# A change to a kernel

A Trainium2 kernel in raw Bass. Each change is traced through the code before it is run; then its result is given, and at the end why.

## The inputs

The reference program's inputs, by name, type and shape:

~~~text
x: float32 [12500, 128]
src: int32 [212500]
dst: int32 [212500]
edge_type_9: int32 [212500]
L0_gnn_W_msg: float32 [128, 128]
L0_gnn_b_msg: float32 [128]
L0_gnn_W_ih: float32 [384, 128]
L0_gnn_W_hh: float32 [384, 128]
L0_gnn_b_ih: float32 [384]
L0_gnn_b_hh: float32 [384]
L1_gnn_W_msg: float32 [128, 128]
L1_gnn_b_msg: float32 [128]
L1_gnn_edge_embed: float32 [9, 128]
L1_gnn_W_ih: float32 [384, 128]
L1_gnn_W_hh: float32 [384, 128]
L1_gnn_b_ih: float32 [384]
L1_gnn_b_hh: float32 [384]
~~~

## The kernel

This version passes the check below. Parts that the changes do not touch are left out, as marked.

~~~python
from contextlib import ExitStack
import concourse.bass as bass
from concourse import mybir
ALU = mybir.AluOpType
ACT = mybir.ActivationFunctionType
AX = mybir.AxisListType
F32 = mybir.dt.float32
F16 = mybir.dt.float16
F8 = mybir.dt.float8e4
I32 = mybir.dt.int32
U32 = mybir.dt.uint32
NODES = 12500
EDGES = 212500
H = 128
TYPES = 9
TC = 12
NT = 125
NTILES = NODES // NT
WT = 4
WN = NT * WT
WINDOWS = NODES // WN
EC = 125
CHUNKS = EDGES // EC
STEPS = 5
EPS = 1e-5
FAR = 1 << 20
def general_path(nc, x, src, dst, etype, W0, W1, b0, b1, bm0, bm1, emb, out):
    with ExitStack() as ctx:
        def sb(name, shape, dt=F32):
            return ctx.enter_context(nc.sbuf_tensor(name, shape, dt))
        def psum(name, shape, dt=F32):
            return ctx.enter_context(nc.psum_tensor(name, shape, dt))
        def sem(name):
            return ctx.enter_context(nc.semaphore(name))
        rows = nc.dram_tensor("state", [NODES, H], F32, kind="Internal").ap()
        sums = nc.dram_tensor("edge_sums", [NODES, H + TC], F32, kind="Internal").ap()
# ... lines 37 to 54 left out
        same = sb("same", [EC, EC])
# ... lines 56 to 65 left out
        agg = sb("agg", [H, WN])
        r_g = sb("r_g", [H, WN])
        z_g = sb("z_g", [H, WN])
        n_g = sb("n_g", [H, WN])
        t_g = sb("t_g", [H, WN])
        d_g = sb("d_g", [H, WN])
# ... lines 72 to 79 left out
        banks = [psum(f"bank{i}", [128, 512]) for i in range(8)]
# ... lines 81 to 84 left out
        def w_ih(layer, gate):
            return w_sb[:, layer, H * (1 + gate):H * (2 + gate)]
        def w_hh(layer, gate):
            return w_sb[:, layer, H * (4 + gate):H * (5 + gate)]
# ... lines 89 to 105 left out
            def _(pool):
                pool.memset(emb_sb[:, :, :], 0.0).then_inc(emb_zero, 1)
                pool.iota(iota_i[:, :], [[1, 128]], base=0, channel_multiplier=-1).then_inc(consts, 1)
# ... lines 109 to 128 left out
            def _(pool):
                pool.iota(iota_i[0:EC, 0:TC], [[1, TC]], base=0, channel_multiplier=0).then_inc(iota_ready, 1)
            @block.vector
            def _(dve):
                dve.wait_ge(iota_ready, 1)
                dve.tensor_copy(iota_t[:, :], iota_i[0:EC, 0:TC]).then_inc(vc, 1)
                dve.wait_ge(vc, 8)
        def take(eng, sem, n=1):
            eng.wait_ge(sem, n)
            eng.sem_inc(sem, -n)
# ... lines 139 to 146 left out
                def _(sp):
                    by_tile = sums.rearrange("(a p) f -> a p f", p=NT)
                    with sp.Fori(0, NTILES // 4) as a:
                        for t in range(4):
                            sp.dma_start(by_tile[a * 4 + t], zeros[:, :]).then_inc(zeroed, 16)
                        take(sp, zeroed, 64)
                    sp.sem_inc(sums_clear, 1)
# ... lines 154 to 198 left out
                def _(pe):
                    with pe.Fori(0, CHUNKS):
                        take(pe, idx_pe)
                        pe.transpose(banks[0][0:EC, 0:EC], out_f[:, 0:1].to_broadcast([EC, EC]), ident[0:EC, 0:EC]).then_inc(bcast, 1)
                        take(pe, same_ready)
                        pe.matmul(banks[1][0:EC, 0:H + TC], same[:, :], msg[:, :], start=True, stop=True).then_inc(sel_done, 1)
# ... lines 205 to 308 left out
P = 128
# ... lines 310 to 317 left out
JOB_COLS = -(-BLOCKS // P)
EXTRA = JOB_COLS
JC = JOB_COLS + 1
WJ = NTILES + WT
TILE = 512
class Fast:
    pass
def take(eng, sem, n=1):
    eng.wait_ge(sem, n)
    eng.sem_inc(sem, -n)
def find_jobs(nc, f, src, dst, etype):
    with ExitStack() as ctx:
        def sb(name, shape, dt=F32):
            return ctx.enter_context(nc.sbuf_tensor(name, shape, dt))
        def sem(name):
            return ctx.enter_context(nc.semaphore(name))
        banks = [ctx.enter_context(nc.psum_tensor(f"sort_bank{i}", [P, 512], F32)) for i in range(8)]
        bufs = [sb("keys_a", [P, COLS]), sb("keys_b", [P, COLS])]
        making = ExitStack()
        def made(name, dt=F32):
            return making.enter_context(nc.sbuf_tensor(name, [EC, CHUNKS], dt))
# ... lines 339 to 342 left out
        raw = [made(n, I32) for n in ("raw_from", "raw_to", "raw_kind")]
        fl = [made(f"fl{i}") for i in range(8)]
        integer, low = made("integer", I32), made("low", I32)
        keys_d = nc.dram_tensor("sorted_keys", [ROWS + 1, P], F32, kind="Internal").ap()
        firsts_d = nc.dram_tensor("first_keys", [ROWS], F32, kind="Internal").ap()
        edges_in, own, sign_ready = sem("edges_in"), sem("own"), sem("sign_ready")
        to_pe, on_psum, off_psum = sem("to_pe"), sem("on_psum"), sem("off_psum")
        own_n = 0
        key_u = bufs[0][:, :].bitcast(U32)
        with nc.Block() as block:
            @block.sync
            def _(sp):
                for t, d in zip(raw, (dst, src, etype)):
                    sp.dma_start(t[:, :], d).then_inc(edges_in, 16)
                sp.wait_ge(edges_in, 48)
            @block.gpsimd
# ... lines 359 to 364 stand in the diff
                def step(ins):
                    nonlocal n
                    n += 1
                    ins.then_inc(own, 1)
                    dve.wait_ge(own, n)
                def floor_div(out, x, d):
                    step(dve.tensor_scalar(fl[6][:, :], x, 0.5, 1.0 / d, ALU.add, ALU.mult))
# ... lines 372 to 374 left out
                    step(dve.tensor_tensor(out, out, fl[7][:, :], ALU.subtract))
                frm, to, kind, tile, window, tmp = (t[:, :] for t in fl[0:6])
# ... lines 377 to 404 left out
        NAT = COLS.bit_length() - 1
# ... lines 406 to 408 left out
        def pairs(buf, j, cols=slice(0, COLS)):
# ... lines 410 to 475 left out
            def _(pe):
                for turn, cur in enumerate(sources()):
                    for b in range(4):
                        pe.wait_ge(to_pe, turn * 4 + b + 1)
                        for i in range(4 * b, 4 * b + 4):
                            ins = pe.transpose(banks[b][:, (i % 4) * P:(i % 4 + 1) * P], bufs[cur][:, i * P:(i + 1) * P], f.ident[:, :])
                        ins.then_inc(on_psum, 1)
            @block.scalar
            def _(act):
                for turn, cur in enumerate(sources()):
                    for b in range(4):
                        act.wait_ge(on_psum, turn * 4 + b + 1)
                        act.copy(bufs[1 - cur][:, b * BANK:(b + 1) * BANK], banks[b][:, :]).then_inc(off_psum, 1)
# ... lines 489 to 498 left out
def cut_jobs(nc, f, sem, sb, banks):
# ... lines 500 to 516 left out
    sums = sb("sums", [P, 2])
    bad = sb("bad", [1, 2])
    stored, firsts_in, shifted_in = sem("stored_keys"), sem("firsts_in"), sem("shifted_in")
    iota_in, rows_ready, rows_in, rows2_in = sem("iota_in"), sem("rows_ready"), sem("rows_in"), sem("rows2_in")
    own, fields, turned, moved, total = sem("own2"), sem("fields"), sem("turned2"), sem("moved"), sem("total")
    field_used = sem("field_used")
    n_pads = KEYS - EDGES
    with nc.Block() as block:
# ... lines 525 to 622 left out
        def _(pe):
            m = 0
            for i in range(3):
                pe.wait_ge(fields, i + 1)
                for c0 in range(0, JC, 4):
                    if m >= 7:
                        pe.wait_ge(moved, m - 6)
                    for c in range(c0, min(c0 + 4, JC)):
                        ins = pe.transpose(banks[m % 7][:, (c - c0) * P:(c - c0 + 1) * P], field[:, c, :], f.ident[:, :])
                    ins.then_inc(turned, 1)
                    m += 1
            pe.matmul(banks[7][0:1, 0:2], f.ones[:, 0:1], sums[:, :], start=True, stop=True).then_inc(total, 1)
        @block.scalar
        def _(act):
            m = 0
            for i, out in enumerate((f.job_from, f.job_to, f.job_kind)):
                for c0 in range(0, JC, 4):
                    width = (min(c0 + 4, JC) - c0) * P
                    act.wait_ge(turned, m + 1)
                    act.activation(out[:, c0 * P:c0 * P + width], banks[m % 7][:, 0:width], ACT.Copy,
                                   bias=-1.0 if i == 0 else 0.0).then_inc(moved, 1)
                    m += 1
                    if m % -(-JC // 4) == 0:
                        act.wait_ge(moved, m)
                        act.sem_inc(field_used, 1)
GROUP = WT
GROUPS = NTILES // GROUP
LOAD = 10
LOADS = NTILES // LOAD
# ... lines 652 to 762 stand in the diff
def network(nc, f, x, xT, out):
    with ExitStack() as ctx:
        def sb(name, shape, dt=F32):
# ... lines 766 to 775 stand in the diff
        res, rows = sb("res_win", [NT, WT, H]), sb("rows_win", [NT, WT, H])
        stats, mv = sb("stats_win", [NT, WT, 6]), sb("mv_win", [NT, WT, 2])
        var, std, rstd = (sb(n + "_win", [NT, WT]) for n in ("var", "std", "rstd"))
        (h_in, res_in, sums_done, high_out, agg_ready, gates_done, rz_ready, pre_n, n_ready, new_ready, back_done,
         var_ready, std_ready, rows_ready, yT_done, yT_ready, msg_done, msg_ready, high_ready, rest_ready, state_out,
         rows_out, own) = (sem(n) for n in
            ("h_in", "res_in", "sums_done", "high_out", "agg_ready", "gates_done", "rz_ready", "pre_n", "n_ready", "new_ready",
             "back_done", "var_ready", "std_ready", "rows_ready", "yT_done", "yT_ready", "msg_done", "msg_ready", "high_ready",
             "rest_ready", "state_out", "rows_out", "own"))
        load_free = [sem(f"load_free{i}") for i in range(SLOTS)]
        load_in = [sem(f"load_in{i}") for i in range(SLOTS)]
        state_d = nc.dram_tensor("state_T", [H, NODES], F32, kind="Internal").ap()
        rows_d = nc.dram_tensor("normed_rows", [NODES, H], F32, kind="Internal").ap()
        def window(a, w):
            return a[:, bass.ds(w * WN, WN)]
        def pe_messages(pe, Lm, of):
            for t in range(WT):
                ins = pe.matmul(msg_ps[0:NT, t * H:(t + 1) * H], of[:, t * NT:(t + 1) * NT], f.w[:, Lm, 0:H], start=True, stop=True)
            ins.then_inc(msg_done, 1)
        def by_tile(ps):
            return ps[0:NT, :].rearrange("p (t f) -> p t f", t=WT)
        def dve_messages(dve, Lm, to, w):
            take(dve, msg_done)
            dve.drain()
            dve.tensor_tensor(msg[:, :, :], by_tile(msg_ps), f.b_msg[0:NT, Lm, :].unsqueeze(1).to_broadcast([NT, WT, H]), ALU.add).then_inc(msg_ready, 1)
            take(dve, high_ready)
            dve.tensor_tensor(rest[:, :, :], msg[:, :, :], to[0:NT, bass.ds(w * WT, WT), 0, :], ALU.subtract).then_inc(rest_ready, 1)
        def act_messages(act, to, w, then=None):
            take(act, msg_ready)
            act.copy(to[0:NT, bass.ds(w * WT, WT), 0, :], msg[:, :, :]).then_inc(high_ready, 1)
            if then:
# ... lines 807 to 837 stand in the diff
                ins = pe.transpose(bank[0:NT, t * H:(t + 1) * H], new[:, t * NT:(t + 1) * NT], f.ident[:, :])
            ins.then_inc(back_done, 1)
        def dve_moments(dve, bank):
            take(dve, back_done)
            take(dve, res_in, 16)
            dve.tensor_tensor(msg[:, :, :], res[:, :, :], by_tile(bank), ALU.add).then_inc(own, 1)
            take(dve, own)
            for t in range(WT):
                last = dve.bn_stats(stats[:, t, :], msg[:, t, :])
            last.then_inc(own, 1)
            take(dve, own)
            for t in range(WT):
                last = dve.bn_aggr(mv[:, t, :], stats[:, t, :])
            last.then_inc(own, 1)
            take(dve, own)
            dve.tensor_scalar(var[:, :], mv[:, :, 1], EPS, None, ALU.add).then_inc(var_ready, 1)
        def dve_normed(dve):
            take(dve, std_ready)
            dve.reciprocal(rstd[:, :], std[:, :]).then_inc(own, 1)
            take(dve, own)
            for t in range(WT):
                last = dve.tensor_scalar(rows[:, t, :], msg[:, t, :], mv[:, t, 0:1], rstd[:, t:t + 1], ALU.subtract, ALU.mult)
            last.then_inc(rows_ready, 1)
# ... lines 861 to 863 left out
        def act_sums(act, parity):
            take(act, sums_done)
            act.copy(high[:, :], sums_ps[parity][0][:, 0:WN]).then_inc(high_out, 1)
        def dve_sums(dve, parity):
            take(dve, high_out)
            dve.scalar_tensor_tensor(out=agg[:, :], in0=sums_ps[parity][1][:, 0:WN], scalar=1.0 / LOW, in1=high[:, :],
                                     op0=ALU.mult, op1=ALU.add).then_inc(agg_ready, 1)
        def first_messages():
            with nc.Block() as block:
                @block.sync
                def _(sp):
                    sp.dma_start(state_d, xT).then_inc(state_out, 16)
                    with sp.Fori(0, WINDOWS) as w:
                        take(sp, state_free)
                        sp.dma_start(h[:, :], window(xT, w)).then_inc(h_in, 16)
                @block.tensor
                def _(pe):
                    with pe.Fori(0, WINDOWS):
                        take(pe, h_in, 16)
                        pe_messages(pe, 0, h)
                @block.vector
                def _(dve):
                    dve.sem_inc(state_free, 1)
                    with dve.Fori(0, WINDOWS) as w:
                        dve_messages(dve, 0, msgs[0], w)
                        dve.sem_inc(state_free, 1)
                @block.scalar
                def _(act):
                    with act.Fori(0, WINDOWS) as w:
                        act_messages(act, msgs[0], w)
            with nc.Block() as block:
                @block.sync
                def _(sp):
                    take(sp, state_free)
                    take(sp, state_out, 16)
        state_free = sem("state_free")
        def advance(now, after_it, norm):
            Lm = 1 if norm else 0
            with nc.Block() as block:
# ... lines 903 to 952 left out
                    def load_state(w):
                        act.dma_start(h[:, :], window(state_d, w)).then_inc(h_in, 16)
                        if norm:
                            act.dma_start(res[:, :, :], windows_of(x)[w]).then_inc(res_in, 16)
                    def post(w, last=False):
                        def move():
                            act.dma_start(window(state_d, w), new[:, :]).then_inc(state_out, 16)
                            if norm:
                                act.dma_start(windows_of(rows_d)[w], rows[:, :, :]).then_inc(rows_out, 16)
                            if not last:
                                load_state(w + 1)
# ... lines 964 to 976 left out
                def _(dve):
                    def post(w):
                        dve.drain()
                        dve_gates(dve, 0)
                        if norm:
                            dve_moments(dve, gates_ps[2])
                            dve_normed(dve)
                            take(dve, yT_done)
                            dve.tensor_copy(new[:, :], turn_ps[:, 0:WN]).then_inc(yT_ready, 1)
                        dve_messages(dve, Lm, msgs[after_it], w)
                        take(dve, state_out, 16)
                        if norm:
                            take(dve, rows_out, 16)
                    dve_sums(dve, 0)
                    with dve.Fori(0, WINDOWS // 2) as pair:
                        post(pair * 2)
                        dve_sums(dve, 1)
# ... lines 994 to 1009 stand in the diff
        kind_sums, kindT = sb("kind_sums", [NT, GROUP, TC]), sb("kindT", [TC, WN])
        agg_msgs = sb("agg_msgs", [H, WN])
        tile_done, tile_out = [sem("tile_done_act"), sem("tile_done_dve")], [sem("tile_out_act"), sem("tile_out_dve")]
# ... lines 1013 to 1019 stand in the diff
            def _(sp):
                by_node = f.tiles_d.rearrange("w p c -> p w c")
# ... lines 1022 to 1028 stand in the diff
            @block.tensor
            def _(pe):
                def transpose_tile(k):
                    w, a = divmod(k, WT)
                    if k % (PART * WT) == 0:
                        take(pe, load_in[w // PART], 16)
                    if k >= 2:
                        take(pe, tile_out[k % 2])
                    for g in range(GROUP):
                        counts = strips[w // PART][0:NT, w % PART, g, :].bitcast(F8)[:, a * NT:(a + 1) * NT]
                        ins = pe.matmul(turn[k % 2][0:NT, g * NT:(g + 1) * NT], counts, ident16[:, :], start=True, stop=True)
                    ins.then_inc(tile_done[k % 2], 1)
                def products(k):
                    for half, ps in enumerate((high_ps, low_ps)):
                        ins = pe.matmul(ps[:, 0:WN], msgs[1][0:NT, k, half, :], turned[k % 4][:, :], start=k == 0, stop=k == NTILES - 1)
                    return ins
                def after(k):
                    if k == KINDS_TURN:
                        take(pe, kinds_ready)
                        for g in range(GROUP):
                            ins = pe.transpose(gates_ps[0][0:TC, g * NT:(g + 1) * NT], kind_sums[:, g, :], f.ident[0:NT, 0:NT])
                        ins.then_inc(kindT_done, 1)
                    if k == EMBED:
                        take(pe, kindT_ready)
                        pe.matmul(gates_ps[1][:, 0:WN], f.emb[:, :], kindT[:, :], start=True, stop=True).then_inc(embed_done, 1)
# ... lines 1054 to 1058 left out
                def window_sums(first):
# ... lines 1060 to 1079 left out
            def _(act):
                def load_state(v):
                    act.dma_start(h[:, :], window(state_d, v)).then_inc(h_in, 16)
                    act.dma_start(res[:, :, :], windows_of(rows_d)[v]).then_inc(res_in, 16)
                def after(k, v, last=False):
# ... lines 1085 to 1088 left out
                    if k == GATES + 10:
                        take(act, pre_n)
                        act.activation(n_g[:, :], t_g[:, :], ACT.Tanh, bias=f.b[:, L, 3:4]).then_inc(n_ready, 1)
# ... lines 1092 to 1098 left out
                def tiles(v=None):
                    for k in range(0, NTILES, 2):
                        take(act, tile_done[0])
                        act.copy(turned[k % 4][:, :], turn[0][0:NT, 0:WN]).then_inc(tile_out[0], 1)
                        if v is not None:
                            after(k, v)
                    act_sums(act, 0)
                load_state(0)
                tiles()
                with act.Fori(1, WINDOWS) as v:
                    tiles(v - 1)
                for k in range(0, NTILES, 2):
                    after(k, WINDOWS - 1, True)
            @block.vector
            def _(dve):
                def after(k):
                    if k == KINDS_TURN + 3:
                        take(dve, kindT_done)
                        dve.tensor_copy(kindT[:, :], gates_ps[0][0:TC, 0:WN]).then_inc(kindT_ready, 1)
                    if k == EMBED + 3:
                        take(dve, embed_done)
# ... lines 1120 to 1136 stand in the diff
                        dve_normed(dve)
                def sum_kinds():
                    dve.drain()
                    dve.tensor_reduce(kind_sums[:, :, :], kinds[:, :, :, :].rearrange("p w g t -> p g t w"), AX.X, ALU.add).then_inc(kinds_ready, 1)
                def tiles(post):
                    if post:
                        sum_kinds()
                    for k in range(1, NTILES, 2):
                        take(dve, tile_done[1])
                        dve.tensor_copy(turned[k % 4][:, :], turn[1][0:NT, 0:WN]).then_inc(tile_out[1], 1)
                        if (k + 1) % (PART * WT) == 0:
                            i = k // (PART * WT)
                            dve.drain()
                            dve.tensor_copy(kinds[:, i * PART:(i + 1) * PART, :, :],
                                            strips[i][0:NT, :, :, :].bitcast(F8)[:, :, :, WN:TILE]).then_inc(load_free[i], 1)
                        if post:
                            after(k)
# ... lines 1154 to 1156 left out
                    dve.scalar_tensor_tensor(out=agg_msgs[:, :], in0=low_ps[:, 0:WN], scalar=1.0 / LOW, in1=high[:, :],
                                             op0=ALU.mult, op1=ALU.add).then_inc(agg_ready, 1)
                dve.tensor_copy(ident16[:, :], f.ident[0:NT, 0:NT]).then_inc(ident_ready, 1)
                for free in load_free:
                    dve.sem_inc(free, 1)
# ... lines 1162 to 1168 left out
def gnn_kernel(nc, x, xT, src, dst, etype, W0, W1, b0, b1, bm0, bm1, emb, out):
    with ExitStack() as ctx:
        f = Fast()
        def sb(name, shape, dt=F32):
            return ctx.enter_context(nc.sbuf_tensor(name, shape, dt))
        def sem(name):
            return ctx.enter_context(nc.semaphore(name))
        f.ident, f.zeros, f.ones = sb("f_ident", [P, P]), sb("f_zeros", [1, P]), sb("f_ones", [P, 1])
        f.general = sb("general", [1, 1], I32)
        f.tiles_d = nc.dram_tensor("adjacency", [WINDOWS, P, NTILES * WORDS], U32, kind="Internal").ap()
        f.w, f.b = sb("f_w", [H, 2, 7 * H]), sb("f_b", [H, 2, 7])
        f.b_msg, f.emb = sb("f_b_msg", [P, 2, H]), sb("f_emb", [TC, H])
        f.w_ih = lambda layer, gate: f.w[:, layer, H * (1 + gate):H * (2 + gate)]
        f.w_hh = lambda layer, gate: f.w[:, layer, H * (4 + gate):H * (5 + gate)]
        diff = sb("f_diff", [P, P], I32)
        diff_ready, zeroed, weights_in, made = sem("diff_ready"), sem("emb_zeroed"), sem("weights_in"), sem("made")
        with nc.Block() as block:
            @block.sync
            def _(sp):
                for i, (W, b, bm) in enumerate(((W0, b0, bm0), (W1, b1, bm1))):
                    sp.dma_start(f.w[:, i, :], W).then_inc(weights_in, 16)
                    sp.dma_start(f.b[:, i, :], b).then_inc(weights_in, 16)
                    sp.dma_start(f.b_msg[:, i, :], bm.to_broadcast([P, H])).then_inc(weights_in, 16)
# ... lines 1192 to 1195 left out
            def _(pool):
                pool.memset(f.emb[:, :], 0.0).then_inc(zeroed, 1)
                pool.iota(diff[:, :], [[1, P]], base=0, channel_multiplier=-1).then_inc(diff_ready, 1)
            @block.vector
            def _(dve):
                dve.memset(f.zeros[:, :], 0.0)
                dve.memset(f.ones[:, :], 1.0)
                dve.wait_ge(diff_ready, 1)
                dve.tensor_scalar(f.ident[:, :], diff[:, :], 0.0, None, ALU.is_equal).then_inc(made, 1)
# ... lines 1205 to 1220 stand in the diff
    import numpy as np
    import concourse.bacc as bacc
    from concourse import mybir
    from concourse.bass_utils import run_bass_kernel_spmd
    def weights(msg, ih, hh):
        return np.concatenate([np.asarray(a).T for a in (msg, ih, hh)], axis=1)
# ... lines 1227 to 1249 left out
~~~

## The check

Each version is built for the chip and then run in the instruction-level simulator with its race detector on. The run must end, and the outputs must be finite and agree with the reference within bounds. A version can fail by a data race, a semaphore race, a deadlock, NaN or inf, wrong values, a read of memory that it has not written, or a refusal by the build. The simulator fills memory that was never written with NaN and refuses most reads of bytes that still belong to an earlier tile. The race detector takes semaphore waits and drains, with what follows from them, as order. Queue order serves between TensorE's matmuls and transposes, except in the row-tile case below; on another engine it does not order a compute instruction's write after an earlier compute instruction's read, whatever the distance. It also counts as data races, when nothing orders them, two engines on one PSUM bank and 32-partition quadrant, reads included; two matmuls from different row tiles of one tiling mode into one bank and quadrant; and two Pool instructions in which different Q7 cores both read or both write the same 16 partitions, the cores being counted from each operand's start partition. A wait on an engine's compute instruction covers its earlier compute instructions. Most reads of SBUF or PSUM bytes last written under another tensor's name are refused, padding included.

## Change 1, to the kernel above

~~~diff
--- before.py
+++ after.py
@@ -359,6 +359,8 @@
             def _(pool):
                 pool.iota(lane[:, :], [[1, 1]], base=0, channel_multiplier=1).then_inc(sign_ready, 1)
                 pool.memset(bufs[0][:, :].bitcast(I32), PAD_CODE << CODE_SHIFT).then_inc(sign_ready, 1)
+                pool.wait_ge(sign_ready, 2)
+                pool.memset(f.msgs0[96:P, :, :, :], 0.0)
             @block.vector
             def _(dve):
                 n = 0
@@ -652,111 +654,6 @@
 SLOTS = 5
 BATCH = 8
 WORDS = TILE // 4
-def build(nc, f):
-    with ExitStack() as ctx:
-        def sb(name, shape, dt=F32):
-            return ctx.enter_context(nc.sbuf_tensor(name, shape, dt))
-        def sem(name):
-            return ctx.enter_context(nc.semaphore(name))
-        pair = [ctx.enter_context(nc.psum_tensor(f"tile_pair{i}", [P, 2, TILE], F32)) for i in range(2)]
-        col_i = sb("col_i", [P, TILE], I32)
-        col = sb("col", [P, TILE], F16)
-        col_b = sb("col_b", [P, P, BATCH], F16)
-        from_w, to_w, kind_w = (sb(n, [P, WJ], F16) for n in ("from_w", "to_w", "kind_w"))
-        to_f = sb("to_f", [P, WJ])
-        hot_from = [sb(f"hot_from{i}", [P, P, BATCH], F16) for i in range(3)]
-        hot_kind = [sb(f"hot_kind{i}", [P, BATCH, TC], F16) for i in range(3)]
-        hot_to = [sb(f"hot_to{i}", [P, WN], F16) for i in range(BATCH)]
-        strip = [sb(f"strip{i}", [P, GROUP * WORDS], U32) for i in range(SLOTS)]
-        iota_in, col_ready, own = sem("build_iota"), sem("col_ready"), sem("build_own")
-        hot_ready, hot_free = sem("hot_ready"), sem("hot_free")
-        pair_ready, pair_free = sem("pair_ready"), [sem("pair_free0"), sem("pair_free1")]
-        strip_ready, strip_free = sem("strip_ready"), sem("strip_free")
-        strip_out = [sem(f"strip_out{i}") for i in range(SLOTS)]
-        jobs = [(i, c) for i in range(WT) for c in (i, WT + i)] + [(i, WT + i) for i in range(WT, NTILES)]
-        batches = WJ // BATCH
-        ring = [b % 2 for b in range(batches - 1)] + [2]
-        with nc.Block() as block:
-            @block.gpsimd
-            def _(pool):
-                pool.iota(col_i[:, :], [[1, TILE]], base=0, channel_multiplier=0).then_inc(iota_in, 1)
-            @block.vector
-            def _(dve):
-                take(dve, iota_in)
-                dve.tensor_copy(col[:, :], col_i[:, :])
-                dve.tensor_copy(col_b[:, :, :], col_i[:, 0:P].unsqueeze(2).to_broadcast([P, P, BATCH])).then_inc(own, 1)
-                take(dve, own)
-                dve.sem_inc(hot_free, BATCH - 1)
-                with dve.Fori(0, WINDOWS) as w:
-                    dve.drain()
-                    for out, jobs_of in ((from_w, f.job_from), (kind_w, f.job_kind), (to_f, f.job_to)):
-                        dve.tensor_copy(out[:, 0:WT], jobs_of[:, bass.ds(w * WT + EXTRA * P, WT)])
-                        last = dve.tensor_copy(out[:, WT:WJ], jobs_of[:, bass.ds(w * NTILES, NTILES)])
-                    last.then_inc(own, 1)
-                    take(dve, own)
-                    for n, (_, c) in enumerate(jobs):
-                        b, i = divmod(n, BATCH)
-                        if i == 0:
-                            cols = slice(b * BATCH, (b + 1) * BATCH)
-                            dve.tensor_tensor(hot_from[ring[b]][:, :, :], col_b[:, :, :],
-                                              from_w[:, cols].unsqueeze(1).to_broadcast([P, P, BATCH]), ALU.is_equal)
-                            dve.tensor_tensor(hot_kind[ring[b]][:, :, :], col[:, 0:TC].unsqueeze(1).to_broadcast([P, BATCH, TC]),
-                                              kind_w[:, cols].unsqueeze(2).to_broadcast([P, BATCH, TC]), ALU.is_equal)
-                        take(dve, hot_free)
-                        dve.tensor_scalar(hot_to[i][:, :], col[:, 0:WN], to_f[:, c:c + 1], None, ALU.is_equal).then_inc(hot_ready, 1)
-                take(dve, hot_free, BATCH - 1)
-            @block.tensor
-            def _(pe):
-                with pe.Fori(0, WINDOWS):
-                    for n, (slot, c) in enumerate(jobs):
-                        b, i = divmod(c, BATCH)
-                        half = slot // 2 % 2
-                        out = pair[half][:, slot % 2, :]
-                        start = n == 0 or jobs[n - 1][0] != slot
-                        stop = n == WJ - 1 or jobs[n + 1][0] != slot
-                        if start and slot % 2 == 0:
-                            take(pe, pair_free[half])
-                        take(pe, hot_ready)
-                        lhs = hot_from[ring[b]][:, :, i]
-                        pe.matmul(out[:, WN:TILE], lhs, hot_kind[ring[b]][:, i, :], start=start, stop=stop,
-                                  skip_group_check=True).then_inc(hot_free, 1)
-                        ins = pe.matmul(out[:, 0:WN], lhs, hot_to[n % BATCH][:, :], start=False, stop=stop, skip_group_check=True)
-                        if stop and slot % 2 == 1:
-                            ins.then_inc(pair_ready, 1)
-            @block.scalar
-            def _(act):
-                act.sem_inc(pair_free[0], 1)
-                act.sem_inc(strip_free, SLOTS)
-                with act.Fori(0, WINDOWS):
-                    for g in range(GROUPS):
-                        take(act, strip_free)
-                        for half in range(2):
-                            take(act, pair_ready)
-                            words = strip[g % SLOTS][:, 2 * half * WORDS:2 * (half + 1) * WORDS]
-                            act.activation(words.bitcast(F8), pair[half][:, :, :].rearrange("p a b -> p (a b)"), ACT.Copy,
-                                           saturate=False).then_inc(strip_ready if half else pair_free[0], 1)
-                take(act, strip_free, SLOTS)
-            @block.sync
-            def _(sp):
-                sp.sem_inc(pair_free[1], 1)
-                with sp.Fori(0, WINDOWS) as w:
-                    def sent(g):
-                        take(sp, strip_out[g % SLOTS], 16)
-                        sp.sem_inc(strip_free, 1)
-                    for g in range(GROUPS):
-                        take(sp, strip_ready)
-                        sp.sem_inc(pair_free[1], 1)
-                        at = (w + g) % GROUPS * (GROUP * WORDS)
-                        sp.dma_start(f.tiles_d[w][:, bass.ds(at, GROUP * WORDS)], strip[g % SLOTS][:, :]).then_inc(strip_out[g % SLOTS], 16)
-                        if g >= SLOTS - 2:
-                            sent(g - SLOTS + 2)
-                    for g in range(GROUPS - SLOTS + 2, GROUPS):
-                        sent(g)
-        with nc.Block() as block:
-            @block.tensor
-            def _(pe):
-                take(pe, pair_free[0])
-                take(pe, pair_free[1])
 def windows_of(a):
     return a.rearrange("(w t p) f -> w p t f", t=WT, p=NT)
 LOW = 2048.0
@@ -766,10 +663,12 @@
             return ctx.enter_context(nc.sbuf_tensor(name, shape, dt))
         def sem(name):
             return ctx.enter_context(nc.semaphore("net_" + name))
-        banks = [ctx.enter_context(nc.psum_tensor(f"net_bank{i}", [P, TILE], F32)) for i in range(8)]
-        sums_ps, gates_ps = (banks[0:2], banks[2:4]), banks[4:8]
+        banks = [ctx.enter_context(nc.psum_tensor(f"net_bank{i}", [P, TILE], F32)) for i in range(4)]
+        pair = [ctx.enter_context(nc.psum_tensor(f"net_pair{i}", [P, 2, TILE], F32)) for i in range(2)]
+        halves = [[p[:, i, :] for i in range(2)] for p in pair]
+        sums_ps, gates_ps = (banks[0:2], halves[0]), banks[2:4] + halves[1]
         msg_ps, turn_ps = gates_ps[0], gates_ps[1]
-        msgs = [sb(f"messages{i}", [P, NTILES, 2, H], F16) for i in range(2)]
+        msgs = [f.msgs0, sb("messages1", [P, NTILES, 2, H], F16)]
         h, agg, high = sb("h_win", [H, WN]), sb("agg_win", [H, WN]), sb("high_win", [H, WN])
         r_g, z_g, n_g, t_g, d_g, new = (sb(n + "_win", [H, WN]) for n in ("r", "z", "n", "t", "d", "new"))
         msg, rest = sb("msg_win", [NT, WT, H]), sb("rest_win", [NT, WT, H])
@@ -807,31 +706,40 @@
                 then()
             take(act, rest_ready)
             act.activation(to[0:NT, bass.ds(w * WT, WT), 1, :], rest[:, :, :], ACT.Copy, scale=LOW)
-        def pe_gates(pe, L):
+        def pe_rz(pe, L):
             take(pe, h_in, 16)
             for g in range(2):
                 pe.matmul(gates_ps[g][:, 0:WN], f.w_ih(L, g), agg[:, :], start=True, stop=False)
-                pe.matmul(gates_ps[g][:, 0:WN], f.w_hh(L, g), h[:, :], start=False, stop=True)
-            pe.matmul(gates_ps[2][:, 0:WN], f.w_ih(L, 2), agg[:, :], start=True, stop=True)
-            pe.matmul(gates_ps[3][:, 0:WN], f.w_hh(L, 2), h[:, :], start=True, stop=True).then_inc(gates_done, 1)
+                ins = pe.matmul(gates_ps[g][:, 0:WN], f.w_hh(L, g), h[:, :], start=False, stop=True)
+            return ins
+        def pe_n(pe, L, ps_i, ps_h):
+            pe.matmul(ps_i[:, 0:WN], f.w_ih(L, 2), agg[:, :], start=True, stop=True)
+            return pe.matmul(ps_h[:, 0:WN], f.w_hh(L, 2), h[:, :], start=True, stop=True)
+        def pe_gates(pe, L):
+            pe_rz(pe, L)
+            pe_n(pe, L, *gates_ps[2:4]).then_inc(gates_done, 1)
         def act_gates(act, L):
             take(act, gates_done)
             act.activation(r_g[:, :], gates_ps[0][:, 0:WN], ACT.Sigmoid, bias=f.b[:, L, 1:2])
             act.activation(z_g[:, :], gates_ps[1][:, 0:WN], ACT.Sigmoid, bias=f.b[:, L, 2:3]).then_inc(rz_ready, 1)
             take(act, pre_n)
             act.activation(n_g[:, :], t_g[:, :], ACT.Tanh, bias=f.b[:, L, 3:4]).then_inc(n_ready, 1)
-        def dve_gates(dve, L):
-            take(dve, rz_ready)
-            dve.scalar_tensor_tensor(out=d_g[:, :], in0=gates_ps[3][:, 0:WN], scalar=f.b[:, L, 6:7], in1=r_g[:, :],
+        def dve_candidate(dve, L, ps_i, ps_h):
+            dve.scalar_tensor_tensor(out=d_g[:, :], in0=ps_h[:, 0:WN], scalar=f.b[:, L, 6:7], in1=r_g[:, :],
                                      op0=ALU.add, op1=ALU.mult).then_inc(own, 1)
             take(dve, own)
-            dve.tensor_tensor(t_g[:, :], d_g[:, :], gates_ps[2][:, 0:WN], ALU.add).then_inc(pre_n, 1)
+            dve.tensor_tensor(t_g[:, :], d_g[:, :], ps_i[:, 0:WN], ALU.add).then_inc(pre_n, 1)
+        def dve_new(dve):
             take(dve, n_ready)
             dve.tensor_tensor(d_g[:, :], h[:, :], n_g[:, :], ALU.subtract).then_inc(own, 1)
             take(dve, own)
             dve.tensor_tensor(t_g[:, :], d_g[:, :], z_g[:, :], ALU.mult).then_inc(own, 1)
             take(dve, own)
             dve.tensor_tensor(new[:, :], t_g[:, :], n_g[:, :], ALU.add).then_inc(new_ready, 1)
+        def dve_gates(dve, L):
+            take(dve, rz_ready)
+            dve_candidate(dve, L, *gates_ps[2:4])
+            dve_new(dve)
         def pe_back(pe, bank):
             take(pe, new_ready)
             for t in range(WT):
@@ -994,16 +902,213 @@
                         post(pair * 2 + 1)
                         dve_sums(dve, 0)
                     post(WINDOWS - 1)
+        def build_and_advance():
+            with ExitStack() as building:
+                def sb(name, shape, dt=F32):
+                    return building.enter_context(nc.sbuf_tensor(name, shape, dt))
+                col_i = sb("col_i", [P, TILE], I32)
+                col = sb("col", [P, TILE], F16)
+                col_b = sb("col_b", [P, P, BATCH], F16)
+                from_w, to_w, kind_w = (sb(n, [P, WJ], F16) for n in ("from_w", "to_w", "kind_w"))
+                to_f = sb("to_f", [P, WJ])
+                hot_from = [sb(f"hot_from{i}", [P, P, BATCH], F16) for i in range(3)]
+                hot_kind = [sb(f"hot_kind{i}", [P, BATCH, TC], F16) for i in range(3)]
+                hot_to = [sb(f"hot_to{i}", [P, WN], F16) for i in range(BATCH)]
+                strip = [sb(f"strip{i}", [P, GROUP * WORDS], U32) for i in range(SLOTS)]
+                group_msgs = [sb(f"group_msgs{i}", [P, GROUP, 2, H], F16) for i in range(SLOTS)]
+                (iota_in, b_own, hot_ready, hot_free, pair_ready, strip_ready, strip_free, strip_seen, summed, rz_done,
+                 rz_taken, n_done) = (sem(n) for n in (
+                    "iota_in", "b_own", "hot_ready", "hot_free", "pair_ready", "strip_ready", "strip_free", "strip_seen", "summed",
+                    "rz_done", "rz_taken", "n_done"))
+                pair_free = [sem("pair_free0"), sem("pair_free1")]
+                strip_out, group_in = ([sem(f"{n}{i}") for i in range(SLOTS)] for n in ("strip_out", "group_in"))
+                jobs = [(i, c) for i in range(WT) for c in (i, WT + i)] + [(i, WT + i) for i in range(WT, NTILES)]
+                batches = WJ // BATCH
+                ring = [b % 2 for b in range(batches - 1)] + [2]
+                BEHIND = 2
+                PE_RZ, PE_N, PE_MSG = 1, 5, 12
+                ACT_RZ, ACT_N, ACT_MSG = 2, 7, 13
+                DVE_RZ, DVE_N, DVE_NEW, DVE_MSG = 4, 7, 9, 15
+                with nc.Block() as block:
+                    @block.gpsimd
+                    def _(pool):
+                        pool.iota(col_i[:, :], [[1, TILE]], base=0, channel_multiplier=0).then_inc(iota_in, 1)
+                    @block.vector
+                    def _(dve):
+                        def window_jobs(w, post):
+                            dve.drain()
+                            for out, jobs_of in ((from_w, f.job_from), (kind_w, f.job_kind), (to_f, f.job_to)):
+                                dve.tensor_copy(out[:, 0:WT], jobs_of[:, bass.ds(w * WT + EXTRA * P, WT)])
+                                last = dve.tensor_copy(out[:, WT:WJ], jobs_of[:, bass.ds(w * NTILES, NTILES)])
+                            last.then_inc(b_own, 1)
+                            take(dve, b_own)
+                            for n, (slot, c) in enumerate(jobs):
+                                b, i = divmod(n, BATCH)
+                                if i == 0:
+                                    cols = slice(b * BATCH, (b + 1) * BATCH)
+                                    dve.tensor_tensor(hot_from[ring[b]][:, :, :], col_b[:, :, :],
+                                                      from_w[:, cols].unsqueeze(1).to_broadcast([P, P, BATCH]), ALU.is_equal)
+                                    dve.tensor_tensor(hot_kind[ring[b]][:, :, :], col[:, 0:TC].unsqueeze(1).to_broadcast([P, BATCH, TC]),
+                                                      kind_w[:, cols].unsqueeze(2).to_broadcast([P, BATCH, TC]), ALU.is_equal)
+                                take(dve, hot_free)
+                                dve.tensor_scalar(hot_to[i][:, :], col[:, 0:WN], to_f[:, c:c + 1], None, ALU.is_equal).then_inc(hot_ready, 1)
+                                if slot % GROUP == GROUP - 1 and (n == WJ - 1 or jobs[n + 1][0] != slot) and post:
+                                    after(slot // GROUP, w - 1)
+                        def after(g, w):
+                            if g == 0:
+                                dve_sums(dve, 0)
+                            if g == DVE_RZ:
+                                take(dve, rz_ready)
+                                dve.sem_inc(rz_taken, 1)
+                            if g == DVE_N:
+                                take(dve, n_done)
+                                dve_candidate(dve, 0, *gates_ps[0:2])
+                            if g == DVE_NEW:
+                                dve_new(dve)
+                            if g == DVE_MSG:
+                                dve_messages(dve, 0, msgs[1], w)
+                                take(dve, state_out, 16)
+                        take(dve, iota_in)
+                        dve.tensor_copy(col[:, :], col_i[:, :])
+                        dve.tensor_copy(col_b[:, :, :], col_i[:, 0:P].unsqueeze(2).to_broadcast([P, P, BATCH])).then_inc(b_own, 1)
+                        take(dve, b_own)
+                        dve.sem_inc(hot_free, BATCH - 1)
+                        window_jobs(0, False)
+                        with dve.Fori(1, WINDOWS) as w:
+                            window_jobs(w, True)
+                        take(dve, hot_free, BATCH - 1)
+                        for g in range(GROUPS):
+                            after(g, WINDOWS - 1)
+                    @block.tensor
+                    def _(pe):
+                        def tiles(g):
+                            for n, (slot, c) in enumerate(jobs):
+                                if slot // GROUP != g:
+                                    continue
+                                b, i = divmod(c, BATCH)
+                                half = slot // 2 % 2
+                                out = pair[half][:, slot % 2, :]
+                                start = n == 0 or jobs[n - 1][0] != slot
+                                stop = n == WJ - 1 or jobs[n + 1][0] != slot
+                                if start and slot % 2 == 0:
+                                    take(pe, pair_free[half])
+                                take(pe, hot_ready)
+                                lhs = hot_from[ring[b]][:, :, i]
+                                pe.matmul(out[:, WN:TILE], lhs, hot_kind[ring[b]][:, i, :], start=start, stop=stop,
+                                          skip_group_check=True).then_inc(hot_free, 1)
+                                ins = pe.matmul(out[:, 0:WN], lhs, hot_to[n % BATCH][:, :], start=False, stop=stop, skip_group_check=True)
+                                if stop and slot % 2 == 1:
+                                    ins.then_inc(pair_ready, 1)
+                        def sums(g):
+                            take(pe, strip_seen)
+                            take(pe, group_in[g % SLOTS], 16)
+                            for i in range(GROUP):
+                                counts = strip[g % SLOTS][0:NT, i * WORDS:(i + 1) * WORDS].bitcast(F8)[:, 0:WN]
+                                for half, ps in enumerate(sums_ps[0]):
+                                    ins = pe.matmul(ps[:, 0:WN], group_msgs[g % SLOTS][0:NT, i, half, :], counts,
+                                                    start=g == 0 and i == 0, stop=g == GROUPS - 1 and i == GROUP - 1)
+                            ins.then_inc(*((summed, 1) if g < GROUPS - 1 else (sums_done, 1)))
+                        def after(g):
+                            if g == 0:
+                                take(pe, agg_ready)
+                                pe.sem_inc(summed, 1)
+                            if g == PE_RZ:
+                                pe_rz(pe, 0).then_inc(rz_done, 1)
+                            if g == PE_N:
+                                take(pe, rz_taken)
+                                pe_n(pe, 0, *gates_ps[0:2]).then_inc(n_done, 1)
+                            if g == PE_MSG:
+                                take(pe, new_ready)
+                                pe_messages(pe, 0, new)
+                        def window_sums(post):
+                            for g in range(GROUPS):
+                                tiles(g)
+                                if post:
+                                    after(g)
+                                if g >= BEHIND:
+                                    sums(g - BEHIND)
+                            for g in range(GROUPS - BEHIND, GROUPS):
+                                sums(g)
+                        window_sums(False)
+                        with pe.Fori(1, WINDOWS):
+                            window_sums(True)
+                        for g in range(GROUPS):
+                            after(g)
+                    @block.scalar
+                    def _(act):
+                        def load_state(w):
+                            act.dma_start(h[:, :], window(state_d, w)).then_inc(h_in, 16)
+                        def after(g, w, last=False):
+                            def move():
+                                act.dma_start(window(state_d, w), new[:, :]).then_inc(state_out, 16)
+                                if not last:
+                                    load_state(w + 1)
+                            if g == ACT_RZ:
+                                take(act, rz_done)
+                                act.activation(r_g[:, :], gates_ps[0][:, 0:WN], ACT.Sigmoid, bias=f.b[:, 0, 1:2])
+                                act.activation(z_g[:, :], gates_ps[1][:, 0:WN], ACT.Sigmoid, bias=f.b[:, 0, 2:3]).then_inc(rz_ready, 1)
+                            if g == ACT_N:
+                                take(act, pre_n)
+                                act.activation(n_g[:, :], t_g[:, :], ACT.Tanh, bias=f.b[:, 0, 3:4]).then_inc(n_ready, 1)
+                            if g == ACT_MSG:
+                                act_messages(act, msgs[1], w, move)
+                        def window_strips(w):
+                            for g in range(GROUPS):
+                                take(act, strip_free)
+                                for half in range(2):
+                                    take(act, pair_ready)
+                                    words = strip[g % SLOTS][:, 2 * half * WORDS:2 * (half + 1) * WORDS]
+                                    act.activation(words.bitcast(F8), pair[half][:, :, :].rearrange("p a b -> p (a b)"), ACT.Copy,
+                                                   saturate=False).then_inc(strip_ready if half else pair_free[0], 1)
+                                if w is not None:
+                                    after(g, w)
+                            act_sums(act, 0)
+                        act.sem_inc(pair_free[0], 1)
+                        act.sem_inc(strip_free, SLOTS)
+                        load_state(0)
+                        window_strips(None)
+                        with act.Fori(1, WINDOWS) as w:
+                            window_strips(w - 1)
+                        for g in range(GROUPS):
+                            after(g, WINDOWS - 1, True)
+                        take(act, strip_free, SLOTS)
+                    @block.sync
+                    def _(sp):
+                        sp.sem_inc(pair_free[1], 1)
+                        with sp.Fori(0, WINDOWS) as w:
+                            def sent(g):
+                                take(sp, strip_out[g % SLOTS], 16)
+                                take(sp, summed)
+                                sp.sem_inc(strip_free, 1)
+                            for g in range(GROUPS):
+                                at = (w + g) % GROUPS * (GROUP * WORDS)
+                                sp.dma_start(group_msgs[g % SLOTS][:, :, :, :], msgs[0][:, bass.ds((w + g) % GROUPS * GROUP, GROUP), :, :]).then_inc(group_in[g % SLOTS], 16)
+                                take(sp, strip_ready)
+                                sp.sem_inc(pair_free[1], 1)
+                                sp.sem_inc(strip_seen, 1)
+                                sp.dma_start(f.tiles_d[w][:, bass.ds(at, GROUP * WORDS)], strip[g % SLOTS][:, :]).then_inc(strip_out[g % SLOTS], 16)
+                                if g >= SLOTS - 2:
+                                    sent(g - SLOTS + 2)
+                            for g in range(GROUPS - SLOTS + 2, GROUPS):
+                                sent(g)
+                with nc.Block() as block:
+                    @block.tensor
+                    def _(pe):
+                        take(pe, pair_free[0])
+                        take(pe, pair_free[1])
+        first_messages()
+        build_and_advance()
         with ExitStack() as ring:
             loads = [ring.enter_context(nc.sbuf_tensor(f"load{i}", [P, LOAD * WORDS], U32)) for i in range(SLOTS)]
-            first_messages()
-            with nc.Fori(0, STEPS // 2):
+            advance(1, 0, False)
+            with nc.Fori(0, STEPS // 2 - 1):
                 advance(0, 1, False)
                 advance(1, 0, False)
             advance(0, 1, True)
         PART = WINDOWS // SLOTS
         KINDS_TURN, EMBED, GATES, BACK, STORE = 6, 12, 18, 50, 84
-        strips = [sb(f"strips{i}", [P, PART, GROUP, WORDS], U32) for i in range(SLOTS)]
+        strips = [msgs[0][:, :, :, :].rearrange("p k t f -> p (k t f)").bitcast(U32)[:, i * PART * GROUP * WORDS:(i + 1) * PART * GROUP * WORDS]
+                  .rearrange("p (w g c) -> p w g c", w=PART, g=GROUP) for i in range(SLOTS)]
         turned = [sb(f"turned{i}", [NT, WN], F16) for i in range(4)]
         ident16 = sb("ident16", [NT, NT], F16)
         kinds = sb("kinds", [NT, WINDOWS, GROUP, TC])
@@ -1013,7 +1118,7 @@
         ident_ready = sem("ident_ready")
         kinds_ready, kindT_done, kindT_ready, embed_done, agg_full = (
             sem(n) for n in ("kinds_ready", "kindT_done", "kindT_ready", "embed_done", "agg_full"))
-        turn, (high_ps, low_ps) = banks[2:4], sums_ps[0]
+        turn, (high_ps, low_ps) = sums_ps[1], sums_ps[0]
         L = 1
         with nc.Block() as block:
             @block.sync
@@ -1022,7 +1127,7 @@
                 with sp.Fori(0, WINDOWS) as v:
                     for i in range(SLOTS):
                         take(sp, load_free[i])
-                        sp.dma_start(strips[i][:, :, :, :].rearrange("p w g c -> p w (g c)"),
+                        sp.dma_start(strips[i].rearrange("p w g c -> p w (g c)"),
                                      by_node[:, i * PART:(i + 1) * PART, bass.ds(v * GROUP * WORDS, GROUP * WORDS)]).then_inc(load_in[i], 16)
                 for free in load_free:
                     take(sp, free)
@@ -1120,17 +1225,9 @@
                         dve.tensor_tensor(agg[:, :], agg_msgs[:, :], gates_ps[1][:, 0:WN], ALU.add).then_inc(agg_full, 1)
                     if k == GATES + 7:
                         take(dve, rz_ready)
-                        dve.scalar_tensor_tensor(out=d_g[:, :], in0=gates_ps[3][:, 0:WN], scalar=f.b[:, L, 6:7], in1=r_g[:, :],
-                                                 op0=ALU.add, op1=ALU.mult).then_inc(own, 1)
-                        take(dve, own)
-                        dve.tensor_tensor(t_g[:, :], d_g[:, :], gates_ps[2][:, 0:WN], ALU.add).then_inc(pre_n, 1)
+                        dve_candidate(dve, L, *gates_ps[2:4])
                     if k == GATES + 13:
-                        take(dve, n_ready)
-                        dve.tensor_tensor(d_g[:, :], h[:, :], n_g[:, :], ALU.subtract).then_inc(own, 1)
-                        take(dve, own)
-                        dve.tensor_tensor(t_g[:, :], d_g[:, :], z_g[:, :], ALU.mult).then_inc(own, 1)
-                        take(dve, own)
-                        dve.tensor_tensor(new[:, :], t_g[:, :], n_g[:, :], ALU.add).then_inc(new_ready, 1)
+                        dve_new(dve)
                     if k == BACK + 5:
                         dve_moments(dve, gates_ps[0])
                     if k == BACK + 21:
@@ -1205,16 +1302,13 @@
                 dve.wait_ge(weights_in, 112)
                 dve.tensor_tensor(f.b[:, :, 1:3], f.b[:, :, 1:3], f.b[:, :, 4:6], ALU.add).then_inc(made, 1)
                 dve.wait_ge(made, 2)
-        jobs = ExitStack()
-        f.job_from, f.job_to, f.job_kind = (jobs.enter_context(nc.sbuf_tensor(n, [P, JC * P], F16))
-                                            for n in ("job_from", "job_to", "job_kind"))
+        f.msgs0 = sb("messages0", [P, NTILES, 2, H], F16)
+        f.job_from, f.job_to, f.job_kind = (sb(n, [P, JC * P], F16) for n in ("job_from", "job_to", "job_kind"))
         find_jobs(nc, f, src, dst, etype)
         general = nc.values_load(f.general[0:1, 0:1])
         with nc.If(general != 0):
             general_path(nc, x, src, dst, etype, W0, W1, b0, b1, bm0, bm1, emb, out)
         with nc.Else():
-            build(nc, f)
-            jobs.close()
             network(nc, f, x, xT, out)
 def kernel(x, src, dst, edge_type_9, L0_gnn_W_msg, L0_gnn_b_msg, L0_gnn_W_ih, L0_gnn_W_hh, L0_gnn_b_ih, L0_gnn_b_hh,
            L1_gnn_W_msg, L1_gnn_b_msg, L1_gnn_edge_embed, L1_gnn_W_ih, L1_gnn_W_hh, L1_gnn_b_ih, L1_gnn_b_hh):
~~~

### Trace

1. Hunks in order.
 - find_jobs, Pool: waits `sign_ready` 2, then memsets `f.msgs0[96:P]`.
 - `build` is removed.
 - network PSUM becomes four single banks plus two `[P, 2, TILE]` pairs; `msgs[0]` becomes `f.msgs0`.
 - `pe_gates` and `dve_gates` are split into `pe_rz`, `pe_n`, `dve_candidate`, `dve_new`.
 - `build_and_advance` is added, with `group_msgs`, `strip_seen`, `summed`, `rz_done`, `rz_taken`, `n_done`, `group_in`.
 - The step schedule changes.
 - `strips` become views of `msgs[0]`; `turn` becomes `sums_ps[1]`.
 - The last block calls the split helpers.
 - `f.msgs0` and the job arrays become permanent.

2. Space in build_and_advance. Constants are about 10.3 KB, msgs0 is 100·2·128·2 = 51200, and the jobs are about 3·5376 = 16128 if JC is 21. Network tiles: messages1 51200, nine windows 18000, msg/rest/res/rows 8192, small ones 176. That is near 155200. Build tiles: 2048+1024+2048+624+416+6144+576+8000+10240+10240 = 41360. The sum is about 196600, against about 208 KiB (212992) usable by the Trainium skill's SBUF page. It fits. find_jobs shows 16384 of keys plus 13·6800 = 88400 over about 77600, near 182400; lines 339 to 342 and the tiles of cut_jobs and general_path are left out, so those totals cannot be formed.

3. PSUM: 4 + 2·2 = 8 banks. `sums_ps[0]` is banks 0,1; `gates_ps[0:2]` is banks 2,3; tiles use both pairs. In the new block, sums, gates and tiles are disjoint. In the last block `turn` is pair 0, sums are banks 0,1, and gates are banks 2,3 and pair 1. Disjoint also.

4. Who writes msgs0 before `sp.dma_start(group_msgs..., msgs[0][:, ...])`, which reads all 128 partitions? `act_messages` writes 0:125 for all 25 windows, both halves; Pool's memset gives 96:128. Partitions 125 to 127 are thus covered. The memset follows another Pool write whose cores are counted from partition 0, but `pool.wait_ge(sign_ready, 2)` orders them. Does a left-out DVE line decrement `sign_ready`? Not visible; the printed part of that block uses plain `wait_ge`. The memset has no increment and relies on the block's end, as the final `act.activation(to...)` of first_messages does before the next block reads it.

5. Step count. Previously 2·2+1 = 5 steps. Now build_and_advance (0→1), advance(1,0), Fori(0,1) with two, and advance(0,1,True): 5, with parities 0→1, 1→0, 0→1, 1→0, 0→1. The last block reads `msgs[1]`, so msgs[0] is dead when strips overwrite it.

6. Strip views: 100·2·128 F16 = 12800 U32 words; each view is 5·4·128 = 2560, and five fill 12800 exactly. The tensor name is one, and DMA writes whole views before `load_in` is taken.

7. Data pairing. Strip g of window w goes to column group `(w + g) % GROUPS`; `group_msgs` loads tiles `(w + g) % GROUPS * GROUP`. For w=3, g=24: both group 2. The operands are [125,128] and [125,500], within one bank. High goes to bank 0, low to bank 1, as `dve_sums(dve, 0)` expects.

8. Slot reuse. SP at g issues into slot g%5, last used by g-5. `sent(g-5)` ran at iteration g-2 and took `strip_out` and `summed`. At g=5, sent(0) ran at g=3. The next window's g=0 reuses slot 0 of group 20, released at g=23. ACT's strip write is gated by `strip_free`, now given only after both the DMA and PE's read. PE's read of the strip follows strip_ready → `strip_seen`.

9. `summed` counts. PE gives 24 from g=0..23, then `pe.sem_inc(summed, 1)` after `agg_ready`. Could that sequencer increment pass the matmul increment of g=23? agg_ready follows high_out, sums_done and hence matmul 24, which completes after 23, so no. 25 given, 25 taken per window.

10. Window boundary, w=0 to 1: SP sits in sent(24) until PE's after(0). PE first does tiles(0): slot 0 takes pair_free[0], given by ACT at group 24; slot 2 takes pair_free[1], given by SP before sent(24). DVE's after(0) comes after n=7, where it needs one hot_free from the new window, and job 0 can run. ACT's act_sums needs sums_done, which PE issued. ACT's group 0 needs the 26th strip_free: 5 initial plus 21 sent. PE continues, summed rises, SP goes on. After the last window, the final `after` loops supply the same events.

11. Gate chain. pe_rz at g=1 overwrites banks 2,3; DVE's last reads of them precede its `agg_ready`. ACT's reads end at `rz_ready`; DVE passes that as `rz_taken` at g=4, then PE writes n at g=5. DVE reads at g=7 after `n_done`. pe_messages rewrites bank 2 after `new_ready`, later than the candidate reads. Buffers r, z, n, t, d follow these same waits; the next t write comes after msg_done, itself after new_ready.

12. The tightest wait: ACT at g=13 takes `msg_ready`, while DVE supplies it only at g=15. Group 15 ends at job 67; DVE needs 68 credits, 7 initial, so 61 from PE: job 60, first of group 14. Slot 56 uses pair_free[0], which ACT gave in group 13; slot 58 uses pair_free[1], which SP gave on strip_ready 13. PE therefore finishes group 14 (64 frees), and sums(12) needs only strips already seen. DVE reaches after(15), where msg_done came from PE's after(12). No cycle. ACT at 7 waits for DVE's after(7), which needs n_done from PE's g=5; it also clears.

13. State movement. ACT issues the `new` DMA and the next h load after msg_ready, which follows dve_new and PE's reads of h. `state_out` is taken before DVE rewrites new. h_in: 25 loads, 25 takes. state_out: 25 each.

14. Hot rings. PE's filtered `tiles(g)` keeps ascending n, so the ring and hot_free arithmetic still holds: writing batch b follows completion of jobs through 8b-9, which covers batch b-2. from_w rewrites follow `dve.drain()`. DVE's `rest` rewrite follows a later high_ready from ACT, covering ACT's earlier read.

15. Operand rules: candidate and sums take one PSUM input each; the memset starts at partition 96 with 32 partitions, in SBUF. The dynamic SBUF source slice of a DMA steps partitions in dim 0 only. First_messages leaves state_free and state_out at zero.

16. Weighing: no fault follows from the printed lines. The riskiest new access is the rotating group_msgs refill against PE's delayed sums, closed by `take(sp, summed)` in sent. Remaining risk lies in left-out space and in the sign_ready consumer. The forecast is that the version passes.

Verdict before the run: it passes the check (chance of passing: 82 in 100).

### Result

The version passed the check.

## Why change 1 passed

A near version failed with a data race:

~~~text
RaceCondition: Serialization hazard (Pool instruction with Q7 core 6 writing SBUF partitions 96-111 then Pool instruction with Q7 core 0 writing SBUF partitions 96-111): the earlier instruction is Pool instruction #8 and engine Pool is only synchronized with Pool instructions through #7 when the current instruction issues; two Q7 cores both reading, or both writing, the same 16 SBUF partitions at the same time can corrupt data and hang the Pool engine (seen on trn2 hardware). Make the Pool engine wait for the earlier instruction's completion before it issues the current one.
Earlier instruction:
[cut]
~~~

From that version to this one:

~~~diff
--- before.py
+++ after.py
@@ -359,6 +359,7 @@
             def _(pool):
                 pool.iota(lane[:, :], [[1, 1]], base=0, channel_multiplier=1).then_inc(sign_ready, 1)
+                pool.memset(bufs[0][:, :].bitcast(I32), PAD_CODE << CODE_SHIFT).then_inc(sign_ready, 1)
+                pool.wait_ge(sign_ready, 2)
                 pool.memset(f.msgs0[96:P, :, :, :], 0.0)
-                pool.memset(bufs[0][:, :].bitcast(I32), PAD_CODE << CODE_SHIFT).then_inc(sign_ready, 1)
             @block.vector
             def _(dve):
@@ -1118,5 +1119,5 @@
         kinds_ready, kindT_done, kindT_ready, embed_done, agg_full = (
             sem(n) for n in ("kinds_ready", "kindT_done", "kindT_ready", "embed_done", "agg_full"))
-        turn, (high_ps, low_ps) = banks[2:4], sums_ps[0]
+        turn, (high_ps, low_ps) = sums_ps[1], sums_ps[0]
         L = 1
         with nc.Block() as block:
~~~

The place most easily broken is Pool's opening in `find_jobs`. `pool.memset(bufs[0][:, :].bitcast(I32), ...)` covers all 128 partitions, so the cores count from partition 0 and core 6 writes 96-111. `pool.memset(f.msgs0[96:P, :, :, :], 0.0)` starts at 96, so core 0 writes those same partitions. Program order does not hold one Q7 core behind another.

Here `pool.wait_ge(sign_ready, 2)` stands between the two. The `iota` and the keys memset each add 1, so Pool passes only when both have completed.

The near version issued the `msgs0` memset first after the `iota`, with no wait. Its message names core 6 as the earlier writer and core 0 as the later. The likely earlier instruction is therefore the `iota` over `lane`, starting at partition 0, and the later one the `msgs0` memset. The keys memset behind it would have met the same hazard in reverse; not run. The message supplies the deciding rule: two cores must not both write the same 16 partitions unless Pool waits for the earlier completion.

The memset must also stay, since the `group_msgs` load reads all 128 partitions while `act_messages` writes only 0 to 124.

On a chip. No chip run of this version is shown, and a pass in the simulator leaves that open.

The trace in hindsight. The forecast was right. Step 4 decided it: it saw that cores are counted from partition 0 in the earlier Pool write and closed the hazard with `pool.wait_ge(sign_ready, 2)`. It did not set out core 6 against core 0, or name the `iota`. Step 2 left totals open over left-out tiles, and rested on a supposed JC of 21; the build's acceptance settles space. Step 4 left open a left-out `sign_ready` consumer; the pass settles that for the simulator. Step 12's counts recompute: group 15 ends at job 67, and 68 takes less 7 credits need 61 frees, met by job 60; the completed run agrees.

When a Pool write with a nonzero start partition is added beside full-height Pool instructions, map each operand's Q7 cores from its own start and look for a completion wait, a drain or a block's end between any two in which different cores both read or both write the same 16 partitions.
